# A change to a kernel

A Trainium2 kernel in raw Bass. Each change is traced through the code before it is run; then its result is given, and at the end why.

## The inputs

From the reference program:

~~~python
kernel_name = 'mk_adaln_d1_jaxref_r8_d071d9'
_drawn_inputs = setup_inputs
def setup_inputs(seed: int=0):
    np.random.seed(seed)
    _w = jnp.asarray
    def _L0_attn_setup():
        import jax, jax.numpy as jnp
        import numpy as np
        BLOCK_H = 32
        BLOCK_W = 32
        N_FEAT = 512
        K_FEAT = 512
        key = jax.random.key(seed)
        k1, k2, k3 = jax.random.split(key, 3)
        data = jax.random.normal(k1, (4, 128, K_FEAT), dtype=jnp.float32)
        weight = jax.random.normal(k2, (N_FEAT, K_FEAT), dtype=jnp.float32) * 0.02
        nb, kb = (N_FEAT // BLOCK_H, K_FEAT // BLOCK_W)
        block_pattern = jax.random.randint(k3, (nb, kb), 0, 2, dtype=jnp.int32)
        mask = jnp.repeat(jnp.repeat(block_pattern, BLOCK_H, axis=0), BLOCK_W, axis=1)
        return {'data': data, 'weight': weight, 'mask': mask}
    _L0_attn_in = _L0_attn_setup()
    def _L0_ffn_setup():
        import jax, jax.numpy as jnp
        import numpy as np
        HIDDEN = 512
        INTER = 1376
        SPARSITY = 0.5
        def _ternary_weight(key, out_dim, in_dim, sparsity):
            k_mask, k_sign = jax.random.split(key)
            nonzero = jax.random.bernoulli(k_mask, 1.0 - sparsity, (out_dim, in_dim))
            sign = jnp.where(jax.random.bernoulli(k_sign, 0.5, (out_dim, in_dim)), 1.0, -1.0)
            return (nonzero * sign).astype(jnp.float32)
        key = jax.random.key(seed)
        kx, kg, ku, kd, ksg, ksu, ksd = jax.random.split(key, 7)
        x = jax.random.normal(kx, (4, 256, HIDDEN), dtype=jnp.float32)
        Wg = _ternary_weight(kg, INTER, HIDDEN, SPARSITY)
        Wu = _ternary_weight(ku, INTER, HIDDEN, SPARSITY)
        Wd = _ternary_weight(kd, HIDDEN, INTER, SPARSITY)
        ag = jax.random.uniform(ksg, (INTER,), dtype=jnp.float32, minval=0.5, maxval=1.5) / np.sqrt(HIDDEN)
        au = jax.random.uniform(ksu, (INTER,), dtype=jnp.float32, minval=0.5, maxval=1.5) / np.sqrt(HIDDEN)
        ad = jax.random.uniform(ksd, (HIDDEN,), dtype=jnp.float32, minval=0.5, maxval=1.5) / np.sqrt(INTER)
        return {'x': x, 'Wg': Wg, 'Wu': Wu, 'Wd': Wd, 'ag': ag, 'au': au, 'ad': ad}
    _L0_ffn_in = _L0_ffn_setup()
    _L0_c = _w((lambda *s: np.random.randn(*s).astype(np.float32) * 0.05)(2, 512))
    _L0_wmod = _w((lambda *s: np.random.randn(*s).astype(np.float32) * 0.05)(512, 6 * 512) * 512 ** (-0.5))
    _d = {'L0_attn_data': _L0_attn_in['data'], 'L0_attn_weight': _L0_attn_in['weight'], 'L0_attn_mask': _L0_attn_in['mask'], 'L0_ffn_Wg': _L0_ffn_in['Wg'], 'L0_ffn_Wu': _L0_ffn_in['Wu'], 'L0_ffn_Wd': _L0_ffn_in['Wd'], 'L0_ffn_ag': _L0_ffn_in['ag'], 'L0_ffn_au': _L0_ffn_in['au'], 'L0_ffn_ad': _L0_ffn_in['ad'], 'L0_c': _L0_c, 'L0_wmod': _L0_wmod}
    _x0 = _d['L0_attn_data']
    _d['L0_attn_data'] = jax.random.normal(jax.random.fold_in(jax.random.key(seed), 1), (2, 512, 512), dtype=_x0.dtype)
    del _x0
    return _d
def setup_inputs(seed=0):
    import zlib
    import numpy as np
    out = dict(_drawn_inputs(seed))
    spreads = {}
    factors = {'L0_ffn_ag': 3.044, 'L0_ffn_au': 3.55, 'L0_ffn_ad': 3.581}
    for name, (base, spread) in spreads.items():
        noise = np.random.default_rng([zlib.crc32(name.encode()), seed]).standard_normal(out[name].shape)
        drawn = base * np.exp(spread * noise) if base else spread * noise
        out[name] = jnp.asarray(drawn.astype(out[name].dtype))
    for name, factor in factors.items():
        out[name] = (out[name] * factor).astype(out[name].dtype)
    return out
~~~

## The kernel

This version passes the check below. Parts that the changes do not touch are left out, as marked.

~~~python
from contextlib import ExitStack
import concourse.bass as bass
from concourse import mybir
F32 = mybir.dt.float32
F32R = mybir.dt.float32r
I32 = mybir.dt.int32
U16 = mybir.dt.uint16
U8 = mybir.dt.uint8
ALU = mybir.AluOpType
ACT = mybir.ActivationFunctionType
AX_X = mybir.AxisListType.X
AX_XY = mybir.AxisListType.XY
P = 128
D = 512
KT = D // P
NB = 2
TT = 4
SEQ = TT * P
F = 1376
C = -(-F // P)
FT = F - (C - 1) * P
BLK = 32
NBLK = D // BLK
EPS = 1e-5
GATE_MIN = 0.25
# ... lines 26 to 44 stand in the diff
def adaln_block(nc, x, att_w, att_mask, cond, mod_ln1, mod_ln2, mod_gate, w_gu, w_gu_tail, w_down,
                scales, scales_tail, down_scale, out):
    with ExitStack() as ctx:
        def sb(name, shape, dt=F32):
            return ctx.enter_context(nc.sbuf_tensor(name, shape, dt))
        def sem(name):
            return ctx.enter_context(nc.semaphore(name))
        xt = sb("xt", [P, NB * TT, D])
        xn = sb("xn", [P, TT, D])
        ht = sb("ht", [P, NB, KT, 2, SEQ], F32R)
        hbuf = sb("hbuf", [P, 2, SEQ])
        awork = sb("awork", [P, KT, D])
        maskt = sb("maskt", [P, KT, D], I32)
        in_split = sb("in_split", [P, 3, 2, D], F32R)
        modw = sb("modw", [P, 3, KT, D])
        rows = sb("rows", [P, 3, P])
# ... lines 61 to 71 left out
        sc = sb("sc", [P, KT, MOST * SHIFT])
        ident = sb("ident", [P, P])
        blkones = sb("blkones", [P, P])
        onerow = sb("onerow", [P, 1])
        onecol = sb("onecol", [P, 1])
        msum = sb("msum", [P, KT, NBLK])
        keep = sb("keep", [P, KT, NBLK])
        colv = sb("colv", [P, 2, KT, NB])
        modc = sb("modc", [P, 2, KT, 4])
        bns = sb("bns", [P, 2 * NB, TT, 6])
        mv = sb("mv", [P, 2 * NB, TT, 2])
        veps = sb("veps", [P, 2 * NB, TT])
        rstd = sb("rstd", [P, 2 * NB, TT])
        mhalf = sb("mhalf", [P, TT])
        chk = sb("chk", [P, C])
        flagv = sb("flagv", [P, len(GROUPS)])
        flags = sb("flags", [1, len(GROUPS)], I32)
        gates = maskt[:, :, :].bitcast(F32)
        early = wffn[:, TURN_CHUNK:H1_CHUNK, :].rearrange("p c n -> p (c n)")
# ... lines 91 to 96 stand in the diff
            .rearrange("p (b k t) -> p b k t", b=NB, k=KT)
        silu_g = awork[:, 0:2, :]
        inner = awork[:, 2:4, :]
        def raw_gu(c, u, k):
            return wffn[:, c, (u * KT + k) * P:(u * KT + k + 1) * P]
        def raw_d(c):
            return wffn[:, c, 2 * D:3 * D]
        def whi_d(s):
            return ht[:, 0, 1, 0, :] if s == STEPS - 1 else whi_dn[:, s % 3, :]
        def inner_part(s, part):
            return ht[:, 0, 0, part, :] if s == STEPS - 1 else in_split[:, s % 3, part, :]
        bank = [ctx.enter_context(nc.psum_tensor(f"bank{i}", [P, D], F32)) for i in range(8)]
        d_cond = sem("d_cond")
        d_x = [sem(f"d_x{t}") for t in range(NB * TT)]
        d_ln1 = [sem(f"d_ln1_{k}") for k in range(KT)]
        d_att = [sem(f"d_att{k}") for k in range(KT)]
        d_mask = [sem(f"d_mask{k}") for k in range(KT)]
        d_ln2 = [sem(f"d_ln2_{k}") for k in range(2)]
        d_gate = [sem(f"d_gate{k}") for k in range(2)]
        d_ffn = [sem(f"d_ffn{c}") for c in range(C)]
# ... lines 117 to 122 left out
        consts_ok = sem("consts_ok")
        silu_c = sem("silu_c")
        rows_done = sem("rows_done")
        rows_copied = sem("rows_copied")
        cols_done = sem("cols_done")
        cols_ok = sem("cols_ok")
        modc_ok = sem("modc_ok")
# ... lines 130 to 135 left out
        grow_ok = sem("grow_ok")
# ... lines 137 to 139 left out
        blk_done = sem("blk_done")
        keep_ok = sem("keep_ok")
        masked = sem("masked")
        bn_done = sem("bn_done")
        stats_ok = sem("stats_ok")
        veps_ok = sem("veps_ok")
# ... lines 146 to 151 stand in the diff
        att_done = sem("att_done")
# ... lines 153 to 159 stand in the diff
        flag_ok = sem("flag_ok")
        wgu_hi = sem("wgu_hi")
        wd_hi = sem("wd_hi")
# ... lines 163 to 174 left out
        half_read = sem("half_read")
        def wait_down(eng, s):
            if s % C == C - 1:
# ... lines 178 to 213 stand in the diff
                    sp.wait_ge(h_ok, 2 * TT)
                if c == H1_CHUNK:
                    sp.wait_ge(att_done, NB * TT)
                if c < C - 1:
                    sp.dma_start(wffn[:, c, 0:2 * D], w_gu[c]).then_inc(d_ffn[c], 16)
                    sp.dma_start(raw_d(c), w_down[c * P:(c + 1) * P, :]).then_inc(d_ffn[c], 16)
                else:
                    sp.wait_ge(tail_zero, 1)
                    sp.dma_start(wffn[:, c, 0:2 * D].rearrange("p (n i) -> p n i", i=P)[:, :, 0:FT],
# ... lines 223 to 229 stand in the diff
                                 modw[BLK * i:BLK * (i + 1), 0, :, j * P:(j + 1) * P]).then_inc(d_blocks[j], 16)
            sp.wait_ge(grow_ok, 1)
            for b in range(NB):
                sp.dma_start(gate_line[b], grow[b * KT:(b + 1) * KT, :]).then_inc(d_line, 16)
            sp.wait_ge(d_line, 16 * NB)
            sp.wait_ge(msum_ok, KT)
            sp.dma_start(gates[:, NB:2 * NB, :].rearrange("p b n -> p (b n)"),
                         gate_line.rearrange("b k i -> (b k i)").partition_broadcast(P))\
              .then_inc(d_gates, 16)
            for n in range(BY_POOL):
                sp.wait_ge(out_ok, n + 1)
                sp.dma_start(out[n * P:(n + 1) * P, :], xt[:, n, :]).then_inc(d_out, 16)
            sp.wait_ge(d_out, 16 * (NB * TT + 1))
        @block.gpsimd
        def _(pool):
            pool.memset(ident[:, :], 0.0).then_inc(ident_z, 1)
            pool.memset(mhalf[:, :], -0.5).then_inc(ident_z, 1)
            pool.wait_ge(ident_z, 2)
            pool.affine_select(out=ident[:, :], in_=ident[:, :], compare_op=ALU.not_equal, fill=1.0,
                               base=0, pattern=[[-1, P]], channel_multiplier=1).then_inc(ident_ok, 1)
            def inverse_deviation(q, half):
                two = slice(2 * half, 2 * half + 2)
                pool.wait_ge(stats_ok, TT * q + 2 * half + 2)
                pool.tensor_scalar(veps[:, q, two], mv[:, q, two, 1], EPS, None, ALU.add)\
                    .then_inc(veps_ok, 1)
                pool.wait_ge(veps_ok, 2 * q + half + 1)
# ... lines 256 to 263 stand in the diff
                pool.tensor_tensor(w, w, keep[:, k, :].unsqueeze(2).to_broadcast([P, NBLK, BLK]),
                                   ALU.mult).then_inc(masked, 1)
            def add_to_x(b, t):
                n = b * TT + t
                pool.wait_ge(att_read, n + 1)
# ... lines 269 to 279 stand in the diff
                inverse_deviation(2 + b, 0)
                inverse_deviation(2 + b, 1)
                if b == 0:
                    pool.wait_ge(att_done, NB * TT)
                    pool.memset(wffn[:, C - 1, :], 0.0).then_inc(tail_zero, 1)
            for n in range(BY_POOL):
                pool.wait_ge(acc_read, n + 1)
                pool.tensor_tensor(xt[:, n, :], xt[:, n, :], xn[:, n % TT, :], ALU.add)\
                    .then_inc(out_ok, 1)
        @block.scalar
        def _(act):
            act.dma_start(condt[:, :, :], cond).then_inc(d_cond, 16)
            act.dma_start(scal[:, 0:C - 1, :], scales).then_inc(d_small, 16)
            act.dma_start(adc[:, :], down_scale).then_inc(d_small, 16)
            act.wait_ge(zeroed, 2)
            act.dma_start(scal[0:FT, C - 1, :], scales_tail).then_inc(d_small, 16)
            act.wait_ge(d_cond, 16)
            act.wait_ge(zeroed, 3)
# ... lines 298 to 318 stand in the diff
                act.activation(gates[:, n, :], src[:, :], ACT.Copy).then_inc(gate_ok, 1)
            def modulate(n):
# ... lines 321 to 327 stand in the diff
                    dst = hbuf[:, n % 2, :]
# ... lines 329 to 335 stand in the diff
                act.wait_ge(d_ffn[c], 32)
                if c == C - 1:
                    act.wait_ge(tail_zero, 1)
                if c:
                    act.wait_ge(checked, c)
                low = wffn[:, c, :].bitcast(U16).rearrange("p (n h) -> p n h", h=2)[:, :, 0]
                act.activation(junk[:, :], low, ACT.Copy, accum_out=chk[:, c:c + 1])\
                   .then_inc(checked, 1)
            def round_gu(s):
                act.wait_ge(d_ffn[s % C], 32)
                if s >= 2:
                    act.wait_ge(up_mm, s - 1)
                act.activation(whi_gu[:, s % 2, :], wffn[:, s % C, 0:2 * D], ACT.Copy)\
                   .then_inc(wgu_hi, 1)
            def round_d(s):
                if s == STEPS - 1:
                    act.wait_ge(up_mm, C)
# ... lines 353 to 388 stand in the diff
                if s + 1 < STEPS:
                    round_gu(s + 1)
                if s == 0:
                    for _ in range(CHECKS_AT[s]):
                        check_chunk(next(check_at))
# ... lines 394 to 398 left out
                act.activation(silu_g[:, s % 2, :], bank[gu_bank(s, 0)][:, :], ACT.Silu,
                               scale=scal[:, s % C, 0:1]).then_inc(silu_ok, 1)
# ... lines 401 to 404 left out
                if s == 5:
                    act.wait_ge(gate_done, NB + 1)
                    act.activation(grow[:, :], bank[3][0:KT * NB, 0:P], ACT.Copy).then_inc(grow_ok, 1)
                if 6 <= s < 10:
                    modulate(6 + s)
            for n in range(BY_POOL, NB * TT - 1):
                act.wait_ge(out_last, n - BY_POOL + 1)
                act.dma_start(out[n * P:(n + 1) * P, :], xt[:, n, :]).then_inc(d_out, 16)
            n = NB * TT - 1
            for i in range(2):
                cols = slice(i * HALF, (i + 1) * HALF)
                act.wait_ge(out_last, n - BY_POOL + 1 + i)
                act.dma_start(out[n * P:(n + 1) * P, cols], xt[:, n, cols]).then_inc(d_out, 16)
        @block.vector
        def _(dve):
            dve.memset(blkones[:, :], 0.0).then_inc(zeroed, 1)
            dve.memset(scal[:, C - 1, :], 0.0).then_inc(zeroed, 1)
            dve.memset(sc[:, :, :], 0.0).then_inc(zeroed, 1)
            dve.wait_ge(zeroed, 3)
            for g in range(P // BLK):
                s = slice(g * BLK, (g + 1) * BLK)
                dve.memset(blkones[s, s], 1.0).then_inc(consts_ok, 1)
            dve.memset(onecol[:, :], 1.0).then_inc(consts_ok, 1)
            scale_rows = ident[:, 0:2 * KT * NB].rearrange("p (k v b) -> p v b k", v=2, b=NB)[:, 0, :, :]
            dve.wait_ge(ident_ok, 1)
            dve.tensor_reduce(onerow[:, :], scale_rows, AX_XY, ALU.add).then_inc(consts_ok, 1)
            def stats(q, t):
                n = q * TT + t
                if q < 2:
                    dve.wait_ge(d_x[n], 16)
                else:
                    dve.wait_ge(x1_ok, n - NB * TT + 1)
# ... lines 437 to 442 stand in the diff
                if q >= 2:
                    dve.wait_ge(x1_ok, TT * (q - 1))
                if q == 3:
                    dve.wait_ge(rows_done, SETS)
                for t in tiles:
                    if t % 2 == 0:
                        dve.wait_ge(rstd_ok, 2 * q + t // 2 + 1)
                        dve.wait_ge(stats_ok, TT * q + t + 2)
                    dst, src = xn[:, t, :], xt[:, q % NB * TT + t, :]
                    if q % NB == 1:
                        dst = xq[:, t, :, :, :] if q == 3 else \
                            xq0.rearrange("p j (t k c) -> p t j k c", t=TT, c=BLK)[:, t, :, :, :]
                        dst = dst.rearrange("p j k c -> p k j c")
                        src = src.rearrange("p (k j c) -> p k j c", k=KT, c=BLK)
# ... lines 457 to 465 stand in the diff
            def transpose_blocks(k):
                for j in range(P // BLK):
                    dve.wait_ge(d_blocks[j], 16 * (P // BLK))
                dve.wait_ge(xt_done, 3 * TT)
                dve.transpose(xn[:, k, :].rearrange("p (t i c) -> p t i c", t=TT, c=BLK), xb[:, :, :, k, :])\
                   .then_inc(xt_done, 1)
            def sum_mask(k):
                dve.wait_ge(d_mask[k], 16)
                dve.tensor_reduce(msum[:, k, :], maskt[:, k, :].rearrange("p (b i) -> p b i", i=BLK),
# ... lines 475 to 494 stand in the diff
                i = n - NB * KT + 1
                dve.wait_ge(h_ok, n + 1)
                dve.tensor_copy(ht[:, b, k, 0, :], hbuf[:, n % 2, :]).then_inc(h_hi, 1)
                dve.wait_ge(h_hi, i)
                dve.tensor_tensor(ht[:, b, k, 1, :], hbuf[:, n % 2, :],
                                  ht[:, b, k, 0, :].bitcast(F32), ALU.subtract).then_inc(h_lo, 1)
            def guard_gate(layer):
                dve.wait_ge(cols_ok, layer + 1)
                g = colv[:, layer, :, :]
                half_sign, gate = gscr[:, layer, :, :], gcol[:, layer, :, :]
                dve.tensor_scalar(half_sign, g, 0.0, 0.5, ALU.is_ge, ALU.subtract)\
                   .then_inc(gate_s, 1)
                dve.wait_ge(gate_s, layer + 1)
                dve.scalar_tensor_tensor(gate, half_sign, 2.0, g, ALU.mult, ALU.mult)\
                   .then_inc(gate_a, 1)
                dve.wait_ge(gate_a, layer + 1)
                dve.scalar_tensor_tensor(gate, gate, GATE_MIN, half_sign, ALU.max, ALU.mult)\
                   .then_inc(gate_m, 1)
                if layer == 1:
# ... lines 514 to 517 left out
                    dve.tensor_tensor(by_batch, gate, adc[:, :].unsqueeze(2).to_broadcast([P, KT, NB]),
                                      ALU.mult).then_inc(gcol_ok, 1)
            def gate_linear(b, t):
                n = b * TT + t
                dve.wait_ge(att_done, n + 1)
                dve.wait_ge(gate_ok, b + 1)
                dve.wait_ge(xt_done, 3 * TT if b else TT)
                if b:
                    dve.wait_ge(x1_ok, TT)
                dve.scalar_tensor_tensor(xn[:, t, :], bank[4 * b + t][:, :], 2.0, gates[:, b, :],
                                         ALU.mult, ALU.mult).then_inc(att_read, 1)
            def flag_vector(g):
                a, z = GROUPS[g]
                dve.wait_ge(checked, z)
                dve.tensor_reduce(flagv[:, g:g + 1], chk[:, a:z], AX_X, ALU.max)\
                   .then_inc(flagv_ok, 1)
            def read_flag(g):
                dve.wait_ge(flag_done, g + 1)
                dve.tensor_scalar(flags[0:1, g:g + 1], bank[3][0:1, 0:1], 0.0, None, ALU.is_gt)\
                   .then_inc(flag_ok, 1)
            def ffn_inner(s):
# ... lines 539 to 545 left out
                dve.scalar_tensor_tensor(inner[:, s % 2, :], bank[gu_bank(s, 1)][:, :],
                                         scal[:, c, 1:2], silu_g[:, s % 2, :],
                                         ALU.mult, ALU.mult).then_inc(inner_ok, 1)
# ... lines 549 to 554 left out
                dve.tensor_tensor(lo, inner[:, s % 2, :], hi.bitcast(F32), ALU.subtract)\
                   .then_inc(in_lo, 1)
            def gate_ffn(b, t):
# ... lines 558 to 560 left out
                dve.wait_ge(h_ok, 4 * TT)
                if b:
                    dve.wait_ge(out_ok, TT)
                dve.scalar_tensor_tensor(xn[:, t, :], bank[4 + t][:, :], 2.0, gates[:, 2 + b, :],
                                         ALU.mult, ALU.mult).then_inc(acc_read, 1)
# ... lines 566 to 598 stand in the diff
            flag_vector(0)
            read_flag(0)
            split(10)
            split(11)
            for s in range(STEPS):
# ... lines 604 to 612 stand in the diff
                    stats(3, 1)
                if s == 1:
                    stats(3, 2)
                    stats(3, 3)
                if s == 2:
                    normalise(3)
# ... lines 619 to 624 left out
                if s == C + LAG - 1:
                    for t in range(TT):
                        gate_ffn(0, t)
            for t in range(TT - 1):
# ... lines 629 to 631 left out
                dve.tensor_tensor(xt[:, n, :], xt[:, n, :], xn[:, t, :], ALU.add)\
                   .then_inc(out_last, 1)
            n = NB * TT - 1
            for i, src in enumerate((bank[7], bank[3])):
                cols = slice(i * HALF, (i + 1) * HALF)
                dve.wait_ge(half_mm, i + 1)
                dve.scalar_tensor_tensor(xn[:, TT - 1, cols], src[:, cols], 2.0, gates[:, 3, cols],
                                         ALU.mult, ALU.mult).then_inc(half_read, 1)
                dve.wait_ge(half_read, i + 1)
                dve.tensor_tensor(xt[:, n, cols], xt[:, n, cols], xn[:, TT - 1, cols], ALU.add)\
# ... lines 642 to 681 stand in the diff
                    pe.wait_ge(h_ok, n - 1)
                for t in range(TT):
                    last = pe.transpose(dst[:, t * P:(t + 1) * P], xn[:, t, k * P:(k + 1) * P],
# ... lines 685 to 692 stand in the diff
                    if t < 2:
                        pe.wait_ge(h_ok, 3 + t)
                    else:
                        pe.wait_ge(gate_ok, t - 1)
                last = pe.matmul(bank[4 * b + t][:, :], h1[:, b, k, t * P:(t + 1) * P],
                                 awork[:, k, :], start=(k == 0), stop=(k == KT - 1))
                if k == KT - 1:
                    last.then_inc(att_done, 1)
            def gate_all(layer, b, dst):
                for k in range(KT):
                    last = pe.transpose(dst[:, k * P:(k + 1) * P],
                                        gcol[:, layer, k, b:b + 1].to_broadcast([P, P]),
                                        ident[:, :])
# ... lines 706 to 711 stand in the diff
            def load_flag(g):
                pe.wait_ge(flag_ok, g + 1)
                general.append(pe.value_load(flags[0:1, g:g + 1], min_val=0, max_val=1))
            def gate_up_product(s, u, k, part, native):
                b, c = divmod(s, C)
                w = whi_gu[:, s % 2, (u * KT + k) * P:(u * KT + k + 1) * P]
                h = ht[:, b, k, part, :]
                if native:
                    w, h = raw_gu(c, u, k), h.bitcast(F32)
                return pe.matmul(bank[gu_bank(s, u)][:, :], w, h, start=(k == 0 and part == 0),
# ... lines 722 to 728 stand in the diff
                        for part in range(2):
                            pe.wait_ge(h_lo if part else h_hi, k + 1)
                            for u in range(2):
                                last = gate_up_product(0, u, k, part, native)
                                if k == KT - 1 and part == 1:
                                    last.then_inc(up_mm if u else gate_mm, 1)
# ... lines 735 to 738 left out
            def gate_up(s):
                b, c = divmod(s, C)
                pe.wait_ge(wgu_hi, s + 1)
                def products(native):
                    for u, done in ((0, gate_mm), (1, up_mm)):
                        if u == 1 and s > 1:
                            pe.wait_ge(silu_ok, s)
                        for k in range(KT):
                            if c == 0 and u == 0:
                                pe.wait_ge(h_lo, TT * b + k + 1)
                            for part in range(2):
                                last = gate_up_product(s, u, k, part, native)
                        last.then_inc(done, 1)
                if s == 1:
                    pe.wait_ge(h_ok, 12)
# ... lines 754 to 759 left out
            def down_half(s, i, native):
                c = s % C
                cols = slice(i * HALF, (i + 1) * HALF)
                for part in range(2):
# ... lines 764 to 767 left out
                    last = pe.matmul(bank[7 if i == 0 else 3][:, cols], h, w[:, cols],
# ... lines 769 to 773 left out
            def down_product(s, t, native):
                b, c = divmod(s, C)
                for part in range(2):
# ... lines 777 to 780 left out
                    last = pe.matmul(bank[4 + t][:, :], h, w, start=(c == 0 and part == 0),
# ... lines 782 to 806 left out
            def down_last():
# ... lines 808 to 824 left out
                            down_half(s, i, native)
                with pe.If(general[-1]):
# ... lines 827 to 840 stand in the diff
            pe.wait_ge(ident_ok, 1)
# ... lines 842 to 863 stand in the diff
            for k in range(KT):
                for t in range(TT):
                    linear(0, k, t)
                    for more in between.get((k, t), []):
                        more()
            for k in range(KT):
# ... lines 870 to 906 stand in the diff
                    pe.wait_ge(gcol_ok, 1)
                    pe.transpose(bank[3][0:KT * NB, 0:P],
                                 gscr[:, 1, :, :].rearrange("p k b -> p (k b)"), ident[:, :])\
                      .then_inc(gate_done, 1)
            down_last()
def kernel(L0_attn_data, L0_attn_weight, L0_attn_mask, L0_ffn_Wg, L0_ffn_Wu, L0_ffn_Wd, L0_ffn_ag,
# ... lines 913 to 919 left out
    shape = x.shape
# ... lines 921 to 928 left out
    sc = np.stack([np.asarray(L0_ffn_ag), np.asarray(L0_ffn_au)])
# ... lines 930 to 952 left out
~~~

## The check

Each version is built for the chip and then run in the instruction-level simulator with its race detector on. The run must end, and the outputs must be finite and agree with the reference within bounds. A version can fail by a data race, a semaphore race, a deadlock, NaN or inf, wrong values, a read of memory that it has not written, or a refusal by the build. The simulator fills memory that was never written with NaN and refuses most reads of bytes that still belong to an earlier tile.

## Change 1, to the kernel above

~~~diff
--- before.py
+++ after.py
@@ -26,19 +26,21 @@
 STEPS = NB * C
 WARM_UP = 17
 BY_POOL = TT
-SETS = KT + 2
-BLOCKS = [2, 2, 2, 2, KT, 3 * KT]
-MOST = max(BLOCKS)
+SETS = 4
+SET_OF = [0, 1, 1, 2]
+GATE_AT = 2 * KT
+MOST = 3 * KT
 H1_CHUNK = C + -NB * KT * SEQ // (3 * D)
 TURN_CHUNK = H1_CHUNK - 4
 GRP = P // BLK
-BY_SYNC = 10
+XN_FIRST = 2 * TT
 LAG = 2
+FIRST_ALONE = [0, 3]
 HELD = 4
 HALF = D // 2
 SHIFT = BLK + NB
-CHECKS_AT = {0: 1, 1: 1, 2: 1, 3: 2}
-GROUPS = [(0, 5), (5, C)]
+CHECKS_AT = {0: 1, 1: 1, 2: 1, 3: 1, 4: 1, 5: 1}
+GROUPS = [(0, 4), (4, C - HELD), (C - HELD, C)]
 GROUP_OF = [g for g, (a, b) in enumerate(GROUPS) for _ in range(a, b)]
 def gu_bank(s, u):
     return 3 if (s, u) == (1, 1) else (2 * s + u + 2) % 3
@@ -91,6 +93,7 @@
         xq0 = early[:, 0:TT * D].rearrange("p (j n) -> p j n", n=TT * P)
         xb0 = early[:, TT * D:2 * TT * D].rearrange("p (i n) -> p i n", n=D)
         xturn = early[:, 2 * TT * D:3 * TT * D].rearrange("p (k s) -> p k s", s=SEQ)
+        turn = nc.dram_tensor("turn", (GRP, P, TT * P), F32, kind="Internal").ap()
         xq = modw[:, 0, :, :].rearrange("p t (j k c) -> p t j k c", j=P // BLK, k=KT)
         xb = modw[:, 1, :, :].rearrange("p t (i k c) -> p t i k c", i=P // BLK, k=KT)
         h1 = wffn[:, H1_CHUNK:C, :].rearrange("p c n -> p (c n)")[:, 0:NB * KT * SEQ]\
@@ -146,6 +149,7 @@
         rstd_ok = sem("rstd_ok")
         xn_ok = sem("xn_ok")
         xt_done = sem("xt_done")
+        h_first = sem("h_first")
         h_ok = sem("h_ok")
         h_hi = sem("h_hi")
         h_lo = sem("h_lo")
@@ -153,7 +157,8 @@
         att_read = sem("att_read")
         x1_ok = sem("x1_ok")
         d_blocks = [sem(f"d_blocks{j}") for j in range(P // BLK)]
-        d_turn = [sem(f"d_turn{i}") for i in range(GRP)]
+        d_turn_out = sem("d_turn_out")
+        d_turn = [sem(f"d_turn{j}") for j in range(GRP)]
         checked = sem("checked")
         flagv_ok = sem("flagv_ok")
         flag_done = sem("flag_done")
@@ -178,36 +183,51 @@
                 eng.wait_ge(acc_mm, TT * (s // C + 1))
             else:
                 eng.wait_ge(down_mm, s - s // C + 1)
-        def move_first(eng, n):
-            i, j = divmod(n, GRP)
-            eng.dma_start(xb0[BLK * j:BLK * (j + 1), i, :], xq0[BLK * i:BLK * (i + 1), j, :])\
-               .then_inc(d_turn[i], 16)
         block = ctx.enter_context(nc.Block())
         @block.sync
         def _(sp):
             for t in range(TT):
                 sp.dma_start(xt[:, t, :], x[t * P:(t + 1) * P, :]).then_inc(d_x[t], 16)
-            def load_att(k):
+            def load_mask(k):
                 sp.dma_start(maskt[:, k, :], att_mask[k * P:(k + 1) * P, :]).then_inc(d_mask[k], 16)
+            def load_ln1(k):
                 sp.dma_start(modw[:, k // 2, 2 * (k % 2):2 * (k % 2) + 2, :], mod_ln1[k])\
                   .then_inc(d_ln1[k], 16)
+            def load_att(k):
                 sp.dma_start(awork[:, k, :], att_w[k * P:(k + 1) * P, :]).then_inc(d_att[k], 16)
+            def load_ln2(half):
+                two = slice(2 * half, 2 * half + 2)
+                sp.dma_start(modw[:, 0, two, :], mod_ln2[0][:, two, :]).then_inc(d_ln2[0], 16)
             def load_x(t):
                 sp.dma_start(xt[:, t, :], x[t * P:(t + 1) * P, :]).then_inc(d_x[t], 16)
-            for k in range(KT - 1):
-                load_att(k)
+            load_mask(0)
+            load_ln1(0)
+            load_att(0)
+            load_ln1(1)
+            load_ln1(2)
+            load_mask(1)
+            load_att(1)
             for t in range(TT, NB * TT):
                 load_x(t)
-            load_att(KT - 1)
+            load_mask(2)
+            load_att(2)
+            load_ln1(3)
+            load_mask(3)
+            load_att(3)
             sp.dma_start(modw[:, 2, :, :], mod_gate[0]).then_inc(d_gate[0], 16)
+            for t in range(TT):
+                sp.wait_ge(xn_ok, XN_FIRST + t + 1)
+                sp.dma_start(turn[:, :, t * P:(t + 1) * P].rearrange("j p n -> p j n"),
+                             xq0[:, :, t * P:(t + 1) * P]).then_inc(d_turn_out, 16)
             sp.wait_ge(rows_done, 2)
-            sp.dma_start(modw[:, 0, :, :], mod_ln2[0]).then_inc(d_ln2[0], 16)
-            sp.wait_ge(xn_ok, 2 * TT)
-            for n in range(BY_SYNC):
-                move_first(sp, n)
-            sp.wait_ge(rows_done, 4)
+            load_ln2(0)
+            sp.wait_ge(d_turn_out, 16 * TT)
+            for j in range(GRP):
+                sp.dma_start(xb0[BLK * j:BLK * (j + 1), :, :],
+                             turn[j].rearrange("(i q) n -> q i n", q=BLK)).then_inc(d_turn[j], 16)
+            load_ln2(1)
+            sp.wait_ge(rows_done, 3)
             sp.dma_start(modw[:, 1, :, :], mod_ln2[1]).then_inc(d_ln2[1], 16)
-            sp.wait_ge(rows_done, KT + 1)
             sp.dma_start(modw[:, 2, :, :], mod_gate[1]).then_inc(d_gate[1], 16)
             for c in range(C):
                 if c == TURN_CHUNK:
@@ -223,7 +243,7 @@
                                  w_gu_tail).then_inc(d_ffn[c], 16)
                     sp.dma_start(wffn[0:FT, c, 2 * D:3 * D], w_down[c * P:F, :])\
                       .then_inc(d_ffn[c], 16)
-            sp.wait_ge(xn_ok, 4 * TT)
+            sp.wait_ge(xn_ok, XN_FIRST + 3 * TT)
             for j in range(P // BLK):
                 for i in range(P // BLK):
                     sp.dma_start(modw[BLK * j:BLK * (j + 1), 1, :, i * P:(i + 1) * P],
@@ -256,8 +276,6 @@
                 pool.tensor_tensor(rstd[:, q, two], veps[:, q, two], mhalf[:, 0:2], ALU.pow)\
                     .then_inc(rstd_ok, 1)
             def mask_weights(k):
-                if k == 0:
-                    pool.wait_ge(xn_ok, TT)
                 pool.wait_ge(d_att[k], 16)
                 pool.wait_ge(keep_ok, k + 1)
                 w = awork[:, k, :].rearrange("p (b i) -> p b i", i=BLK)
@@ -269,11 +287,12 @@
                 pool.tensor_tensor(xt[:, n, :], xt[:, n, :], xn[:, t, :], ALU.add).then_inc(x1_ok, 1)
             inverse_deviation(0, 0)
             inverse_deviation(0, 1)
-            for k in range(KT - 1):
-                mask_weights(k)
+            mask_weights(0)
+            mask_weights(1)
             inverse_deviation(1, 0)
             inverse_deviation(1, 1)
-            mask_weights(KT - 1)
+            mask_weights(2)
+            mask_weights(3)
             for b in range(NB):
                 for t in range(TT):
                     add_to_x(b, t)
@@ -298,21 +317,14 @@
             act.activation(sc[:, :, :].rearrange("p j (i m) -> p j i m", m=SHIFT)[:, :, :, 0:NB],
                            condt[:, :, :].unsqueeze(2).to_broadcast([P, KT, MOST, NB]), ACT.Silu)\
                .then_inc(silu_c, 1)
-            ROWS_BANK = [6, 6, 6, 6, 6, 2]
-            ROWS_SLOT = [0, 1, 0, 1, 2, 0]
-            ROWS_LAST = {2: 0, 3: 1, 5: 2}
             def copy_rows(n):
                 act.wait_ge(rows_done, n + 1)
-                if n in ROWS_LAST:
-                    act.wait_ge(cols_done, ROWS_LAST[n] + 1)
-                if n == KT:
-                    act.activation(rows[:, ROWS_SLOT[n], :], bank[ROWS_BANK[n]][:, 0:P], ACT.Copy)\
-                       .then_inc(rows_copied, 1)
-                else:
-                    if n == 0:
-                        act.wait_ge(consts_ok, 6)
-                    act.activation(rows[:, ROWS_SLOT[n], :], bank[ROWS_BANK[n]][:, 0:P], ACT.Identity,
-                                   bias=onerow[:, 0:1]).then_inc(rows_copied, 1)
+                if n == 0:
+                    act.wait_ge(consts_ok, 6)
+                if n == 3:
+                    act.wait_ge(cols_done, 1)
+                act.activation(rows[:, n % 3, :], bank[2 if n == 3 else 6][:, 0:P], ACT.Identity,
+                               bias=onerow[:, 0:1]).then_inc(rows_copied, 1)
             def copy_gate(n, src):
                 act.wait_ge(gate_done, n + 1)
                 act.wait_ge(msum_ok, KT)
@@ -321,7 +333,7 @@
                 q, k = divmod(n, KT)
                 layer, b = divmod(q, NB)
                 act.wait_ge(xt_done, n + 1)
-                act.wait_ge(modc_ok, k + 1 if layer == 0 else KT + 1)
+                act.wait_ge(modc_ok, SETS if layer else SET_OF[k] + 1)
                 if q < 2:
                     dst = h1[:, b, k, :]
                 else:
@@ -329,7 +341,13 @@
                     if n >= 10:
                         act.wait_ge(h_lo, n - 9)
                 src = [bank[4 + n % 2][:, :], xturn[:, k, :], bank[n % 2][:, :], xn[:, k, :]][q]
-                act.activation(dst, src, ACT.Identity,
+                part = slice(0, SEQ)
+                if n in FIRST_ALONE:
+                    part = slice(P, SEQ)
+                    act.activation(dst[:, 0:P], src[:, 0:P], ACT.Identity,
+                                   bias=modc[:, layer, k, 2 + b:3 + b],
+                                   scale=modc[:, layer, k, b:b + 1]).then_inc(h_first, 1)
+                act.activation(dst[:, part], src[:, part], ACT.Identity,
                                bias=modc[:, layer, k, 2 + b:3 + b],
                                scale=modc[:, layer, k, b:b + 1]).then_inc(h_ok, 1)
             def check_chunk(c):
@@ -353,36 +371,29 @@
                 elif s >= 3:
                     wait_down(act, s - 3)
                 act.activation(whi_d(s), raw_d(s % C), ACT.Copy).then_inc(wd_hi, 1)
-            for k in range(KT - 1):
-                copy_rows(k)
-                modulate(k)
-            act.wait_ge(xn_ok, 2 * TT)
-            move_first(act, BY_SYNC)
-            move_first(act, BY_SYNC + 1)
-            copy_rows(KT - 1)
-            move_first(act, BY_SYNC + 2)
-            move_first(act, BY_SYNC + 3)
-            modulate(KT - 1)
-            copy_rows(KT)
-            move_first(act, BY_SYNC + 4)
-            move_first(act, BY_SYNC + 5)
             check_at = iter(range(C))
+            copy_rows(0)
+            modulate(0)
+            copy_rows(1)
+            modulate(1)
+            modulate(2)
+            copy_rows(2)
+            modulate(3)
+            copy_gate(0, bank[6])
             modulate(4)
+            copy_gate(1, bank[7])
             modulate(5)
-            copy_gate(0, bank[6])
             modulate(6)
             modulate(7)
-            copy_gate(1, bank[7])
             check_chunk(next(check_at))
-            check_chunk(next(check_at))
-            copy_rows(5)
+            copy_rows(3)
             check_chunk(next(check_at))
             check_chunk(next(check_at))
             modulate(8)
             modulate(9)
             check_chunk(next(check_at))
+            modulate(10)
             round_gu(0)
-            modulate(10)
             modulate(11)
             check_chunk(next(check_at))
             for s in range(STEPS):
@@ -437,6 +448,14 @@
                 dve.bn_stats(bns[:, q, t, :], xt[:, n % (NB * TT), :]).then_inc(bn_done, 1)
                 dve.wait_ge(bn_done, n + 1)
                 dve.bn_aggr(mv[:, q, t, :], bns[:, q, t, :]).then_inc(stats_ok, 1)
+            def normalise_half(half, tiles):
+                cols = slice(half * HALF, (half + 1) * HALF)
+                for t in tiles:
+                    if half == 0 and t % 2 == 0:
+                        dve.wait_ge(rstd_ok, t // 2 + 1)
+                        dve.wait_ge(stats_ok, t + 2)
+                    dve.tensor_scalar(xn[:, t, cols], xt[:, t, cols], mv[:, 0, t, 0:1], rstd[:, 0, t:t + 1],
+                                      ALU.subtract, ALU.mult).then_inc(xn_ok, 1)
             def normalise(q, tiles=range(TT)):
                 if q == 2:
                     dve.wait_ge(xt_done, TT * q)
@@ -457,9 +476,10 @@
                     dve.tensor_scalar(dst, src, mv[:, q, t, 0:1], rstd[:, q, t:t + 1],
                                       ALU.subtract, ALU.mult).then_inc(xn_ok, 1)
             def transpose_first(k):
-                for i in range(GRP):
-                    dve.wait_ge(d_turn[i], 16 * GRP)
-                dve.wait_ge(xt_done, TT + k)
+                if k == 0:
+                    for j in range(GRP):
+                        dve.wait_ge(d_turn[j], 16)
+                    dve.wait_ge(xt_done, TT)
                 dve.transpose(xturn[:, k, :].rearrange("p (t i c) -> p i t c", t=TT, c=BLK),
                               xb0.rearrange("p i (t k c) -> p i t k c", t=TT, c=BLK)[:, :, :, k, :])\
                    .then_inc(xt_done, 1)
@@ -475,20 +495,21 @@
                                   AX_X, ALU.add).then_inc(msum_ok, 1)
             def keep_blocks(k):
                 dve.wait_ge(blk_done, k + 1)
-                dve.tensor_scalar(keep[:, k, :], bank[7][:, 0:NBLK], 0.0, None, ALU.is_gt)\
+                dve.tensor_scalar(keep[:, k, :], bank[7][:, P:P + NBLK], 0.0, None, ALU.is_gt)\
                    .then_inc(keep_ok, 1)
             def sum_columns(use, src, first, count, dst):
                 dve.wait_ge(cols_done, use + 1)
                 part = src[:, 0:P].rearrange("p (j r) -> p r j", r=BLK)[:, first * NB:(first + count) * NB, :]
                 return dve.tensor_reduce(dst, part, AX_X, ALU.add)
             def mod_columns(n):
-                if n < KT:
-                    sum_columns(n, bank[7], 0, 2, modc[:, 0, n, :]).then_inc(modc_ok, 1)
+                if n == SETS - 1:
+                    dst = modc[:, 1, :, :]
                 else:
-                    sum_columns(KT + 1, bank[3], 0, 2 * KT, modc[:, 1, :, :].rearrange("p k v -> p (k v)"))\
-                        .then_inc(modc_ok, 1)
+                    dst = modc[:, 0, SET_OF.index(n):SET_OF.index(n) + SET_OF.count(n), :]
+                sum_columns(n, bank[3 if n == SETS - 1 else 7], 0, 2 * dst.shape[1],
+                            dst.rearrange("p k v -> p (k v)")).then_inc(modc_ok, 1)
             def gate_sums(layer):
-                sum_columns(KT + layer, bank[3 if layer else 7], 2 * KT * layer, KT,
+                sum_columns(SETS - 2 + layer, bank[3 if layer else 7], GATE_AT, KT,
                             colv[:, layer, :, :].rearrange("p i b -> p (i b)")).then_inc(cols_ok, 1)
             def split(n):
                 b, k = divmod(n - NB * KT, KT)
@@ -566,33 +587,36 @@
             for t in range(TT):
                 stats(0, t)
             sum_mask(0)
-            normalise(0, (0, 1))
+            normalise_half(0, range(TT))
             keep_blocks(0)
-            normalise(0, (2, 3))
             mod_columns(0)
+            normalise_half(1, range(TT))
             sum_mask(1)
+            mod_columns(1)
             keep_blocks(1)
-            sum_mask(2)
-            mod_columns(1)
-            keep_blocks(2)
             for t in range(TT):
                 stats(1, t)
+            sum_mask(2)
             normalise(1, (0, 1))
-            mod_columns(2)
+            keep_blocks(2)
             normalise(1, (2, 3))
             sum_mask(3)
             keep_blocks(3)
-            mod_columns(3)
+            mod_columns(2)
             gate_sums(0)
             guard_gate(0)
-            for k in range(KT):
-                transpose_first(k)
-            for t in range(TT):
-                gate_linear(0, t)
+            transpose_first(0)
+            gate_linear(0, 0)
+            gate_linear(0, 1)
+            transpose_first(1)
+            gate_linear(0, 2)
+            gate_linear(0, 3)
+            transpose_first(2)
+            transpose_first(3)
             for t in range(TT):
                 stats(2, t)
             normalise(2)
-            mod_columns(4)
+            mod_columns(3)
             gate_sums(1)
             split(8)
             split(9)
@@ -604,9 +628,10 @@
                 if s == 0:
                     for t in range(TT):
                         gate_linear(1, t)
-                if s == 4:
-                    flag_vector(1)
-                    read_flag(1)
+                for g, (first, _) in enumerate(GROUPS):
+                    if s == first - 1:
+                        flag_vector(g)
+                        read_flag(g)
                 ffn_inner(s)
                 if s == 0:
                     stats(3, 0)
@@ -642,40 +667,60 @@
                    .then_inc(out_last, 1)
         @block.tensor
         def _(pe):
-            def mod_rows(n, sources, dst):
-                if n == 0:
-                    pe.wait_ge(silu_c, 1)
-                each = BLOCKS[n] // len(sources)
-                for i in range(BLOCKS[n]):
+            def mod_rows(blocks, dst):
+                for i, (at, source) in enumerate(blocks):
                     for j in range(KT):
-                        last = pe.matmul(dst[BLK * j:BLK * (j + 1), 0:P], sc[:, j, i * BLK:(i + 1) * BLK],
-                                         sources[i // each](j)[:, i % each * P:(i % each + 1) * P],
-                                         start=(i == 0), stop=(i == BLOCKS[n] - 1))
+                        last = pe.matmul(dst[BLK * j:BLK * (j + 1), 0:P], sc[:, j, at * BLK:(at + 1) * BLK],
+                                         source(j), start=(i == 0), stop=(i == len(blocks) - 1))
                 last.then_inc(rows_done, 1)
-            def rows_ln1(k):
-                pe.wait_ge(d_ln1[k], 16)
-                if k:
-                    pe.wait_ge(rows_copied, k)
+            def ln1_block(k, v):
                 m = modw[:, k // 2, 2 * (k % 2):2 * (k % 2) + 2, :].rearrange("p a n -> p (a n)")
-                mod_rows(k, [lambda j: m[:, j * (D // 2):(j + 1) * (D // 2)]], bank[6])
-            def columns(slot, dst):
-                pe.transpose(dst[:, 0:P], rows[:, slot, :], ident[:, :]).then_inc(cols_done, 1)
-            def columns_ln1(k):
-                pe.wait_ge(rows_copied, k + 1)
-                pe.wait_ge(keep_ok, k + 1)
-                columns(k % 2, bank[7])
+                return lambda j: m[:, (2 * j + v) * P:(2 * j + v + 1) * P]
+            def modw_block(slot, i):
+                return lambda j: modw[:, slot, j, i * P:(i + 1) * P]
+            def rows_first():
+                pe.wait_ge(silu_c, 1)
+                pe.wait_ge(d_ln1[0], 16)
+                mod_rows([(v, ln1_block(0, v)) for v in range(2)], bank[6])
+            def rows_second():
+                pe.wait_ge(d_ln1[1], 16)
+                pe.wait_ge(d_ln1[2], 16)
+                pe.wait_ge(rows_copied, 1)
+                mod_rows([(2 * k + v, ln1_block(k + 1, v)) for k in range(2) for v in range(2)], bank[6])
+            def rows_third():
+                pe.wait_ge(d_ln1[3], 16)
+                pe.wait_ge(d_gate[0], 16)
+                pe.wait_ge(rows_copied, 2)
+                mod_rows([(v, ln1_block(3, v)) for v in range(2)] +
+                         [(GATE_AT + i, modw_block(2, i)) for i in range(KT)], bank[6])
+            def rows_last():
+                pe.wait_ge(d_ln2[0], 32)
+                pe.wait_ge(d_ln2[1], 16)
+                pe.wait_ge(d_gate[1], 16)
+                pe.wait_ge(att_read, 3)
+                mod_rows([(KT * slot + i, modw_block(slot, i)) for slot in range(3) for i in range(KT)], bank[2])
+            def columns(n):
+                pe.wait_ge(rows_copied, n + 1)
+                if n == SETS - 1:
+                    pe.wait_ge(att_read, 4)
+                elif n:
+                    pe.wait_ge(modc_ok, n)
+                dst = bank[3 if n == SETS - 1 else 7]
+                pe.transpose(dst[:, 0:P], rows[:, n % 3, :], ident[:, :]).then_inc(cols_done, 1)
             def mask_blocks(k):
                 pe.wait_ge(msum_ok, k + 1)
                 pe.wait_ge(consts_ok, 6)
                 if k:
-                    pe.wait_ge(modc_ok, k)
-                pe.matmul(bank[7][:, 0:NBLK], blkones[:, :], msum[:, k, :], start=True, stop=True)\
+                    pe.wait_ge(keep_ok, k)
+                pe.matmul(bank[7][:, P:P + NBLK], blkones[:, :], msum[:, k, :], start=True, stop=True)\
                   .then_inc(blk_done, 1)
             def transposes(n):
                 q, k = divmod(n, KT)
                 dst = bank[4 + n % 2] if q == 0 else bank[n % 2]
                 if k == 0:
-                    pe.wait_ge(xn_ok, TT * (q + 1))
+                    pe.wait_ge(xn_ok, XN_FIRST + TT * q if q else TT)
+                if n == 2:
+                    pe.wait_ge(xn_ok, XN_FIRST)
                 if q == 2 and k < 2:
                     pe.wait_ge(att_read, k + 1)
                 elif n >= 2:
@@ -685,8 +730,12 @@
                                         ident[:, :])
                 last.then_inc(xt_done, 1)
             def linear(b, k, t):
+                alone = TT * b + k in FIRST_ALONE
+                if t == 0 and alone:
+                    pe.wait_ge(h_first, FIRST_ALONE.index(k) + 1)
+                if t == (1 if alone else 0):
+                    pe.wait_ge(h_ok, TT * b + k + 1)
                 if t == 0:
-                    pe.wait_ge(h_ok, TT * b + k + 1)
                     if b == 0:
                         pe.wait_ge(masked, k + 1)
                 if b == 1 and k == 0:
@@ -706,6 +755,8 @@
                 last.then_inc(gate_done, 1)
             def flag_sum(g):
                 pe.wait_ge(flagv_ok, g + 1)
+                if g == 2:
+                    pe.wait_ge(grow_ok, 1)
                 pe.matmul(bank[3][0:1, 0:1], flagv[:, g:g + 1], onecol[:, :], start=True, stop=True)\
                   .then_inc(flag_done, 1)
             general = []
@@ -722,7 +773,7 @@
                                  stop=(k == KT - 1 and part == 1))
             def gate_up_first():
                 pe.wait_ge(wgu_hi, 1)
-                pe.wait_ge(modc_ok, KT + 1)
+                pe.wait_ge(modc_ok, SETS)
                 pe.wait_ge(h_ok, 11)
                 def products(native):
                     for k in range(KT):
@@ -827,14 +878,6 @@
                     products(True)
                 with pe.Else():
                     products(False)
-            def gate_rows():
-                pe.wait_ge(d_gate[0], 16)
-                pe.wait_ge(rows_copied, KT)
-                mod_rows(KT, [lambda j: modw[:, 2, j, :]], bank[6])
-            def gate_columns():
-                pe.wait_ge(rows_copied, KT + 1)
-                pe.wait_ge(modc_ok, KT)
-                columns(2, bank[7])
             def gate_first(b):
                 pe.wait_ge(gate_m, 1)
                 gate_all(0, b, bank[6 + b])
@@ -842,22 +885,18 @@
             for _ in range(WARM_UP):
                 pe.matmul(bank[0][:, 0:P], ident[:, :], ident[:, :], start=True, stop=True)
             mask_blocks(0)
-            rows_ln1(0)
-            columns_ln1(0)
+            rows_first()
+            columns(0)
             transposes(0)
             transposes(1)
-            mask_blocks(1)
             between = {
-                (0, 0): [lambda: rows_ln1(1)],
-                (0, 1): [lambda: columns_ln1(1), lambda: transposes(2)],
-                (0, 2): [lambda: mask_blocks(2)],
-                (0, 3): [lambda: rows_ln1(2)],
-                (1, 0): [lambda: columns_ln1(2)],
-                (1, 2): [lambda: transposes(3), lambda: rows_ln1(3)],
-                (1, 3): [lambda: mask_blocks(3)],
-                (2, 0): [lambda: columns_ln1(3)],
-                (2, 1): [gate_rows],
-                (2, 3): [gate_columns],
+                (0, 0): [rows_second],
+                (0, 1): [lambda: columns(1), lambda: mask_blocks(1)],
+                (0, 2): [lambda: transposes(2)],
+                (1, 0): [lambda: transposes(3)],
+                (1, 1): [lambda: mask_blocks(2)],
+                (2, 1): [lambda: mask_blocks(3), rows_third],
+                (2, 2): [lambda: columns(2)],
                 (3, 1): [lambda: gate_first(0)],
                 (3, 2): [lambda: gate_first(1)],
             }
@@ -870,37 +909,32 @@
                 for t in range(TT):
                     linear(1, k, t)
                     if (k, t) == (1, 0):
-                        pe.wait_ge(d_ln2[0], 16)
-                        pe.wait_ge(d_ln2[1], 16)
-                        pe.wait_ge(d_gate[1], 16)
-                        pe.wait_ge(att_read, 3)
-                        mod_rows(KT + 1, [lambda j: modw[:, 0, j, :], lambda j: modw[:, 1, j, :],
-                                          lambda j: modw[:, 2, j, :]], bank[2])
+                        rows_last()
                     if (k, t) == (1, 2):
-                        pe.wait_ge(rows_copied, SETS)
-                        pe.wait_ge(att_read, 4)
-                        columns(0, bank[3])
-                    if (k, t) == (2, 1):
+                        columns(SETS - 1)
+                    if (k, t) == (1, 3):
                         transposes(8)
                         transposes(9)
+                    if (k, t) == (2, 1):
+                        transposes(10)
                     if (k, t) == (2, 3):
-                        transposes(10)
-                    if (k, t) == (3, 0):
                         transposes(11)
                     if (k, t) == (3, 1):
-                        pe.wait_ge(modc_ok, KT + 1)
+                        pe.wait_ge(modc_ok, SETS)
                         flag_sum(0)
                     if (k, t) == (3, 3):
                         load_flag(0)
             for s in range(STEPS):
-                if s == GROUPS[1][0]:
-                    load_flag(1)
+                for g in range(1, len(GROUPS)):
+                    if s == GROUPS[g][0]:
+                        load_flag(g)
                 if s == 0:
                     gate_up_first()
                 else:
                     gate_up(s)
-                if s == 4:
-                    flag_sum(1)
+                for g in range(1, len(GROUPS)):
+                    if s == GROUPS[g][0] - 1:
+                        flag_sum(g)
                 if LAG <= s < STEPS - HELD + LAG:
                     down(s - LAG)
                 if s == 5:
~~~

### Trace

1. The hunks in order.
 - Constants: SETS 6 to 4, SET_OF, GATE_AT=8, MOST=12, XN_FIRST=8, FIRST_ALONE=[0,3], CHECKS_AT, and GROUPS, now three groups.
 - A DRAM tensor `turn`, and semaphores `h_first`, `d_turn_out`, `d_turn`.
 - SP: load order, ln2[0] in halves, the block turn through `turn`; `XN_FIRST + 3 * TT`.
 - Pool: one `xn_ok` wait dropped, mask order changed.
 - ACT: `copy_rows` over banks 6/2 and three slots, split `modulate`, new order.
 - DVE: `normalise_half`, `keep_blocks` on bank 7 columns 128..143, `mod_columns` over sets, new order, flags per group.
 - PE: `mod_rows` by block list, `columns`, `mask_blocks`, new `between`, earlier transposes, flags per group.

2. Constants. C=11, STEPS=22, H1_CHUNK=8, TURN_CHUNK=4, GROUPS=[(0,4),(4,7),(7,11)]. ACT makes 1+2+1+1=5 checks before its loop and CHECKS_AT holds 6, so 11 in total. The left-out consumer for s>0 is taken as unchanged. `flags` and `flagv` size themselves by len(GROUPS).

3. xn_ok. `normalise_half` gives 4+4=8, `normalise(1)` 12, `normalise(2)` 16, `normalise(3)` 20. SP waits for 9..12, one per tile, and later 20. `transposes(0)` waits for 4, when columns 0..255 (k=0,1) are written; n==2 waits for 8; q=2 waits for 16. All agree.

4. The turn. Each tile's store reads xq0[:, :, 128t..128t+127], the slice that `normalise(1)` wrote before increment 9+t. The reload waits for `16 * TT`, which is all four stores complete. turn[j][32i+q] is xq0[32i+q, j], and it lands in xb0[32j+q, i], as the old moves did. `transpose_first(0)` waits for every d_turn[j]; the later k follow on the same queue. Chunks 4..7 are reloaded after h_ok 8, which is past the reads of xturn. This closes.

5. modw. rows_done 2 follows reads of ln1[1] and ln1[2], so slot 0 is free for both halves of ln2[0]. rows_done 3 follows ln1[3] and gate[0], so slots 1 and 2 are free. `rows_last` waits for 32 on d_ln2[0], the full sum of two DMAs. This closes.

6. Row layout. Block `at` sits at 34·at in sc, and its window starts at 32·at, so it lands in rows 2·at and 2·at+1 of each quadrant; at=11 reaches 23. Could the bias of Identity damage the gate rows in set 2? `onerow` is 1 only at partitions 0,1,4,5,8,9,12,13, while gate rows begin at 16. Set 1 has scales at rows 0,1,4,5, which do receive the one. `mod_columns(1)` reads 8 columns into modc[:,0,1:3,:], shape 2×4. Set 3 fills 16. Slot n%3 is reused only by n=3, after cols_done 1. These close.

7. Split modulate. h_first is 1 at n=0 and 2 at n=3. `linear(0,0,0)` and `linear(0,3,0)` wait for these and read only tokens 0..127; t=1 waits for h_ok. `transposes(2)` still waits for h_ok 1, when both reads of bank 4 are done. This closes.

8. Bank 7, the mask columns against the modulation columns. Old PE waits were `pe.wait_ge(keep_ok, k + 1)` before columns and `pe.wait_ge(modc_ok, k)` before mask blocks, so every PE write followed the last DVE read. Now `columns` waits for rows_copied and, for n of 1 and 2, modc_ok n; `mask_blocks` waits for keep_ok k. Does some other wait still order the pairs?
 - `columns(0)` writes bank 7 columns 0..127 after rows_copied 1. `keep_blocks(0)` reads columns 128..143 after blk_done 1. rows_copied 1 comes from ACT after rows_done 1 and consts_ok 6; neither depends on that DVE read. Unordered.
 - `(0, 1)` issues `columns(1)` and then `mask_blocks(1)`. The latter needs msum_ok 2 and keep_ok 1; DVE gives both before `mod_columns(1)`. That read begins at cols_done 2, just as PE goes on to the matmul into columns 128..143. Unordered, and near in time.
 - `mask_blocks(2)` waits for keep_ok 2, which DVE gives after `mod_columns(1)`. Ordered.
 - `mask_blocks(3)` at (2,1) and `columns(2)` at (2,2): the latter needs rows_copied 3 and modc_ok 2, neither behind `keep_blocks(3)`. Unordered.

9. Do disjoint columns excuse this? A bank is 2 KiB, 512 fp32, so columns 0..127 and 128..143 share one bank, on all four quadrants. The Trainium skill's "PSUM — Partial Sum Buffer" states that a TensorE write and a VectorE access to one bank and quadrant collide even at disjoint columns: an error is raised and the reader mostly gets wrong data. It requires semaphore guards by bank × quadrant. The values themselves would be right without the collision, since each write is a single start matmul or a transpose.

10. Bank 3 and flags. `flag_sum(1)` at s=3 waits for flagv_ok 2, issued on DVE after `ffn_inner(1)`, the reader of bank 3. The s=5 transpose into bank 3 follows `load_flag(1)` at s=4. `flag_sum(2)` at s=6 waits for grow_ok 1, which ACT gives at s=5. DVE at s=3 waits for flag_done 2, and PE's `gate_up(3)` needs only silu_ok 3, which needs no later DVE step in the printed lines. This closes.

11. Deadlock elsewhere. `transposes(8)` at (1,3) needs xn_ok 16, from `normalise(2)`, which needs x1_ok 4 and xt_done 8; those come from `gate_linear(0,·)`, Pool and `transpose_first`, all behind gate_ok 1 from (3,1) of the first batch. `transposes(10)` needs h_ok 9, so ACT must pass copy_rows(3), whose rows_done 4 PE gave at (1,0), and checks of chunks 1 and 2, which SP loads freely. No cycle shows.

12. Weighing. Counts, layouts, the DRAM turn and the flags close. What remains is bank 7: the old keep_ok/modc_ok alternation is gone, leaving three pairs of PE write and DVE read with no order. The earliest is `columns(0)` against `keep_blocks(0)`; the tightest is `mask_blocks(1)` against `mod_columns(1)`. The doubt is whether the check judges PSUM by bank or by bytes, since the byte ranges are disjoint. The forecast is a PSUM bank conflict, reported as a data race.

Verdict before the run: it fails with a data race (chance of passing: 33 in 100).

### Result

The version failed with a data race.

~~~text
PsumBankConflict: PSUM bank conflict (core 0): PE WRITE(bank7) and the earlier DVE READ(bank7) both use PSUM bank 7, partitions 0-31, and nothing orders them: the earlier instruction is DVE instruction #23 and engine PE is only synchronized with DVE instructions through #18.
Prior Instruction I-564 : DVE TensorScalarPtr wait:S[blk_done]>=1 out=[dt.float32@keep_set:[[64, 128], [1, 16]]] in=[dt.float32@bank7_set+128:[[512, 128], [1, 16]], 0] op0=AluOpType.is_gt reverse0=False op1=AluOpType.bypass reverse1=False apply_transpose=False is_tensor_scalar_addr=False is_scalar_tensor_tensor=False is_tensor_tensor_scan=False negate_second_output=False  update:S[keep_ok]++1
Current Instruction I-1069 :  PE Matmult wait:S[rows_copied]>=1 out=[dt.float32@bank7_set:[[512, 128], [1, 128]]] in=[dt.float32@ident_set:[[128, 128], [1, 128]], dt.float32@rows_set:[[384, 128], [1, 128]]] start_tensor_calc=True stop_tensor_calc=True is_transpose=True tile_size=(128, 128) tile_position=(0, 0)  update:S[cols_done]++1
~~~

## Trying a fix

Step 8 found this fault: in the message, PE's transpose of `columns(0)` waits only on `rows_copied` 1, so DVE instruction #23, `keep_blocks(0)`, is unordered against it; PE knows DVE through #18. `columns(2)` and `mask_blocks(1)` need DVE read waits too, as step 8's other pairs.

~~~diff
--- before.py
+++ after.py
@@ -706,4 +706,5 @@
                 elif n:
                     pe.wait_ge(modc_ok, n)
+                pe.wait_ge(keep_ok, KT if n >= 2 else 1)
                 dst = bank[3 if n == SETS - 1 else 7]
                 pe.transpose(dst[:, 0:P], rows[:, n % 3, :], ident[:, :]).then_inc(cols_done, 1)
@@ -713,4 +714,5 @@
                 if k:
                     pe.wait_ge(keep_ok, k)
+                    pe.wait_ge(modc_ok, 2)
                 pe.matmul(bank[7][:, P:P + NBLK], blkones[:, :], msum[:, k, :], start=True, stop=True)\
                   .then_inc(blk_done, 1)
~~~

With `keep_ok` 1 before `columns(0)`, `modc_ok` 2 before `mask_blocks(1)` and `keep_ok` 4 before `columns(2)`, every PE write to bank 7 follows the last DVE read there. The new risk is deadlock, but the PE work that each awaited DVE read waits for is issued earlier: `mask_blocks(0)`, `columns(1)` and `mask_blocks(3)`. Counts stay unchanged. A second fault in left-out lines, such as the check consumer or aliases of `whi_gu`, remains possible; passing is likely. Chance of passing: 83 in 100.

The patched version passed the check.

The run confirms that the three added orders satisfy the check with no second fault behind them; the patched version was not run on a chip. No run tested `keep_ok` 4 or `modc_ok` 2 alone. The patch cures the fault: PE now waits for real DVE reads. It gives up the overlap of those reads with PE's next writes to bank 7 and keeps the change's layout and issue order.

## Why change 1 failed

The rule that decides the case is in the Trainium skill's "PSUM — Partial Sum Buffer": two engines are kept apart by bank and quadrant, and disjoint columns still collide. Before the change, `pe.wait_ge(keep_ok, k + 1)` in `columns_ln1`, `pe.wait_ge(modc_ok, KT)` in `gate_columns` and `pe.wait_ge(modc_ok, k)` ahead of the later mask sums placed each of those PE writes to bank 7 after the last DVE read there.

A chip would be exposed too: the page says colliding reads mostly return wrong data and an error is raised. Whether the two overlap in time was not run.

The trace in hindsight. The forecast was right. Step 8 decided it, naming the reported pair first, and step 9 gave the bank rule. The result settles step 12's doubt: the checker judges by bank.

Step 10 is false in "needs only silu_ok 3": `gate_up` also has `pe.wait_ge(wgu_hi, s + 1)`, so wgu_hi 4, which `round_gu(3)` gives without a later DVE step in the printed lines.

Step 11 is false in "all behind gate_ok 1": `transpose_first(0)` precedes `gate_linear(0, 0)` on DVE and waits for `d_turn` and xt_done 4, not gate_ok. The finding stands without either.

Step 2 took a left-out consumer of the checks as unchanged, and step 10 could not see left-out lines of `gate_up`; the patched version's pass shows no fault there under the check. The other two pairs of step 8, which the message did not reach, are ordered in the patched version.

To carry over. When a change lets two engines use parts of one PSUM bank, list every TensorE write and every ScalarE and VectorE read or write by bank and quadrant. For each two accesses by different engines that share a bank and a quadrant, find the wait, or the chain of waits and queue order, that orders them; separate columns give no protection.
